# A change to a kernel

A Trainium2 kernel in raw Bass. Each change is traced through the code before it is run; then its result is given, and at the end why.

## The inputs

From the reference program:

~~~python
kernel_name = 'mk_seq_postln_d1_jaxref_r8_0b10b1'
~~~

The reference program's inputs, by name, type and shape:

~~~text
L0_attn_x: float32 [4, 1024, 128]
L0_attn_W_qkv: float32 [128, 3072]
L0_attn_W_f: float32 [64, 64]
L0_attn_b_f: float32 [64]
L0_attn_W_out: float32 [1024, 128]
L0_attn_b_out: float32 [128]
L0_ffn_W_exp: float32 [128, 512]
L0_ffn_b_exp: float32 [512]
L0_ffn_up_weights: float32 [9, 256, 2, 2]
L0_ffn_up_bias: float32 [512]
L0_ffn_down_weights: float32 [9, 256, 2, 2]
L0_ffn_W_con: float32 [512, 128]
L0_ffn_b_con: float32 [128]
L0_ffn_down_bias: float32 [128]
~~~

## The kernel

This version passes the check below. Parts that the changes do not touch are left out, as marked.

~~~python
import concourse.bass as bass
from concourse import mybir
from contextlib import ExitStack
def postln_linear_attention_butterfly_ffn_kernel(
    nc: bass.Bass,
    x: bass.AP,
    W_qkv: bass.AP,
    W_f: bass.AP,
    b_f: bass.AP,
    W_out: bass.AP,
    b_out: bass.AP,
    W_exp: bass.AP,
# ... lines 13 to 20 left out
):
# ... lines 22 to 25 left out
    BATCH, N, C = x.shape
    D = W_f.shape[0]
    HD = W_out.shape[0]
    HID = W_exp.shape[1]
    STAGES = up_weights.shape[0]
    PAIRS = HD // 128
    TILES = N // 128
    CH = 512
    CHUNKS = N // CH
    STEPS = CHUNKS * PAIRS
    QUADS = CH // 128
    QT = N // 4
    HT = HID // 128
    ALLCH = BATCH * CHUNKS
# ... lines 40 to 43 left out
    out_view = out.rearrange("b (h t p) c -> (b h) p t c", p=128, h=CHUNKS)
    ctx = ExitStack()
    with ctx:
# ... lines 47 to 59 left out
        wdn_h = sb("wdn_h", [128, HT, 128], fp32r)
        wdn_l = sb("wdn_l", [128, HT, 128], fp32r)
# ... lines 62 to 74 left out
        bcon_col = sb("bcon_col", [128, 1])
        bdn_raw = sb("bdn_raw", [128, 1])
        bdn_col = sb("bdn_col", [128, 1])
# ... lines 78 to 85 left out
        xT_h = sb("xT_h", [128, N], fp32r)
        xT_l = sb("xT_l", [128, N], fp32r)
        q = sb("q", [128, PAIRS, N])
# ... lines 89 to 93 left out
        ksum_cols = sb("ksum_cols", [128, PAIRS, 32])
        m_h = sb("m_h", [128, PAIRS, C], fp32r)
        m_l = sb("m_l", [128, PAIRS, C], fp32r)
# ... lines 97 to 103 left out
        x1 = sb("x1", [128, QUADS, C])
        x1T = sb("x1T", [128, BATCH * N])
        stats = sb("stats", [128, QUADS, 6])
        mean_var = sb("mean_var", [128, QUADS, 2])
        var_eps = sb("var_eps", [128, QUADS])
        rstd = sb("rstd", [128, QUADS])
        y_up = sb("y_up", [128, HID])
        y_bias = sb("y_bias", [1, HID])
        y_dn = sb("y_dn", [128, HID])
        coef_up = sb("coef_up", [128, 2 * HID])
        coef_dn = sb("coef_dn", [128, 2 * HID])
        term = sb("term", [128, 2, HID])
        bias_term = sb("bias_term", [1, 2, HID])
        coef_scratch = nc.dram_tensor("coef_scratch", [2, STAGES, 2 * HID], fp32, kind="Internal").ap()
        stats2 = sb("stats2", [128, QUADS, 6])
        mean_var2 = sb("mean_var2", [128, QUADS, 2])
        var_eps2 = sb("var_eps2", [128, QUADS])
        rstd2 = sb("rstd2", [128, QUADS])
        q_flat = q[:, :, :].rearrange("p a n -> p (a n)")
        wqkv_raw = q_flat[:, 0:3 * HD]
        wout_diag = q_flat[:, 3 * HD:5 * HD].rearrange("p (a h c) -> p a h c", a=PAIRS, h=2)
        wT = q_flat[:, 5 * HD:8 * HD]
        wcon_raw = attnT[:, :].rearrange("p (a c) -> p a c", a=HT)
        term_dve = [attnT[:, :], x1[:, :, :].rearrange("p t c -> p (t c)")]
        hid = [[k[:, 0, :], k[:, 1, :]], [kx[:, :], k_total[:, :]]]
        hid_h = [[k_h[:, 0, :], k_h[:, 1, :]],
                 [x_h[:, :, :].rearrange("p t c -> p (t c)"), x_l[:, :, :].rearrange("p t c -> p (t c)")]]
        hid_l = [[k_l[:, 0, :], k_l[:, 1, :]],
                 [wk_h[:, :], wk_l[:, :]]]
# ... lines 133 to 139 stand in the diff
        pc = pb("pc", [128, CH])
        pd = pb("pd", [128, CH])
        ring = [pz[:, 0:CH], pz[:, CH:2 * CH], pq[:, 0:CH], pq[:, CH:2 * CH]]
        early_ring = [pz[:, 0:CH], pz[:, CH:2 * CH], pa[:, CH:2 * CH]]
        xT_banks = [pz[:, 0:CH], pd[:, :]]
        s_wqkv = [sem(f"{n}_weights_loaded") for n in ("q", "k", "v")]
# ... lines 146 to 183 left out
        s_q = sem("q_relu")
# ... lines 185 to 207 left out
        s_x1 = sem("x1_done")
        s_x1t = sem("x1_transposed")
        s_x1c = sem("x1T_copied")
# ... lines 211 to 216 left out
        s_bc = sem("ffn_biases_done")
# ... lines 218 to 222 left out
        s_fxh = sem("ffn_x_hi")
        s_fxl = sem("ffn_x_lo")
        s_h = sem("hidden_projected")
        s_g = sem("hidden_gelu")
        s_gh = sem("hidden_hi")
        s_glp = sem("hidden_lo_pool")
        s_gld = sem("hidden_lo_dve")
        s_dp = sem("down_projected")
        s_y = sem("yT_done")
        s_yt = sem("y_transposed")
        s_st2 = sem("stats2_done")
# ... lines 234 to 237 left out
        s_out = sem("out_stored")
        HALF_STEPS = STEPS // 2
        HID_POOL = HT - 1
# ... lines 241 to 253 left out
        TURN_SLOT = TILES
        PART_SLOT = FIRST + 2
        PRE = 3
# ... lines 257 to 267 left out
        def _(sp):
            def column(dst, src):
                sp.dma_start(dst, src.rearrange("(p o) -> p o", o=1)).then_inc(s_bias, 16)
            def weights(part):
                cols = slice(part * HD, (part + 1) * HD)
                sp.dma_start(wqkv_raw[:, cols], W_qkv[:, cols]).then_inc(s_wqkv[part], 16)
            weights(1)
            sp.dma_start(xs[:, :, :], xs_view[0, :, :, :]).then_inc(s_xs, 16)
            sp.dma_start(bf_row[:, :], b_f.rearrange("(o n) -> o n", o=1).to_broadcast([128, D])).then_inc(s_bf, 16)
            weights(0)
            for h in range(2):
                sp.dma_start(bf_col[h * D:(h + 1) * D, :], b_f.rearrange("(p o) -> p o", o=1)).then_inc(s_bf, 16)
            weights(2)
            sp.wait_ge(s_zero, 1)
            wo = W_out.rearrange("(a h e) c -> h e a c", h=2, e=D)
            for h in range(2):
                sp.dma_start(wout_diag[h * D:(h + 1) * D, :, h, :], wo[h, :, :, :]).then_inc(s_wout, 16)
            sp.dma_start(y_up[:, :], W_exp).then_inc(s_wffn, 16)
            sp.dma_start(y_bias[:, :], b_exp.rearrange("(a n) -> a n", a=1)).then_inc(s_wffn, 16)
            sp.dma_start(wcon_raw, W_con.rearrange("(a p) c -> p a c", p=128)).then_inc(s_wffn, 16)
            def reorder(way, st):
                w = [up_weights, down_weights][way][st, :, :, :]
                src = w.rearrange("(hi lo) i j -> lo hi (i j)", lo=1 << st)
                dst = coef_scratch[way, st, :].rearrange("(lo hi f) -> lo hi f", lo=1 << st, f=4)
                sp.dma_start(dst, src).then_inc(s_order, 16)
            def load_up(n):
                if n:
                    sp.wait_ge(s_up, 3 * n)
                    sp.wait_ge(s_ub, 3 * n)
                row = coef_scratch[0, n, :].rearrange("(o n) -> o n", o=1)
                sp.dma_start(coef_up[:, :], row.to_broadcast([128, 2 * HID])).then_inc(s_cu, 16)
            def load_down(n):
                if n:
                    sp.wait_ge(s_dn, 3 * n)
                row = coef_scratch[1, STAGES - 1 - n, :].rearrange("(o n) -> o n", o=1)
                sp.dma_start(coef_dn[:, :], row.to_broadcast([128, 2 * HID])).then_inc(s_cd, 16)
            def reorder_steps(first, end):
# ... lines 305 to 307 left out
                sp.wait_ge(s_order, 32 * end)
# ... lines 309 to 315 left out
            column(bcon_col[:, :], b_con)
            column(bdn_raw[:, :], down_bias)
            for i in range(HT):
                column(bup_raw[:, i:i + 1], up_bias[i * 128:(i + 1) * 128])
            sp.dma_start(x_res[:, :, :], xs_view[0, :, :, :]).then_inc(s_xres, 16)
            def load_xs(b):
                sp.wait_ge(s_xTp, CHUNKS * b)
                sp.wait_ge(s_xh, b)
                sp.wait_ge(s_xl, b)
                sp.dma_start(xs[:, :, :], xs_view[b, :, :, :]).then_inc(s_xs, 16)
            load_xs(1)
            for n in range(2, PRE + 1):
                load_up(n)
                load_down(n)
            for b in range(BATCH - 1):
                if b + 2 < BATCH:
                    load_xs(b + 2)
                for n in range(PRE + PER_TURN * b + 1, PRE + PER_TURN * (b + 1) + 1):
                    if n < STAGES:
                        load_down(n)
                        load_up(n)
                    if n == PRE + PER_TURN * b + 1:
                        sp.wait_ge(s_x1p, CHUNKS * (b + 1))
# ... lines 339 to 345 stand in the diff
            g = nc.gpsimd
            g.memset(wf_diag[:, :], 0.0).then_inc(s_wfz, 1)
            g.memset(ident[:, :], 0.0).then_inc(s_const, 1)
            pool.wait_ge(s_const, 1)
            g.affine_select(out=ident[:, :], in_=ident[:, :], compare_op=ALU.not_equal, fill=1.0, base=0,
                            pattern=[[-1, 128]], channel_multiplier=1).then_inc(s_const, 1)
# ... lines 352 to 356 left out
            for part in range(2):
                for half in range(2):
                    rows = head_mask[half * D:(half + 1) * D, :, :]
                    g.affine_select(out=rows, in_=rows, compare_op=ALU.not_equal, fill=1.0,
                                    base=-half - 16 * part, pattern=[[-2, PAIRS], [1, 32]],
                                    channel_multiplier=0).then_inc(s_const, 1)
                    pool.wait_ge(s_const, 4 + 2 * part + half)
            def up_part(n, j):
                w = coef_up[:, :].rearrange("p (j i f) -> p i j f", i=2, f=2)
                y = y_up[:, :].rearrange("p (o j f) -> p o j f", o=1, f=2)
                if j < 2:
                    if j == 0:
                        pool.wait_ge(s_cu, 16 * (n + 1))
                    g.tensor_tensor(term[:, j, :].rearrange("p (i j) -> p i j", i=2), w[:, :, :, j],
                                    y[:, :, :, j].to_broadcast([128, 2, HID // 2]), ALU.mult).then_inc(s_up, 1)
                else:
                    pool.wait_ge(s_up, 3 * n + 2)
                    g.tensor_tensor(y_up[:, :], term[:, 0, :], term[:, 1, :], ALU.add).then_inc(s_up, 1)
# ... lines 375 to 378 left out
            def down_step(n):
                w = coef_dn[:, :].rearrange("p (j i f) -> p i j f", i=2, f=2)
                y = y_dn[:, :].rearrange("p (i j o) -> p i j o", i=2, o=1)
                pool.wait_ge(s_cd, 16 * (n + 1))
                pool.wait_ge(s_dn, 3 * n)
                for i in range(2):
                    g.tensor_tensor(term[:, i, :].rearrange("p (j f) -> p j f", f=2), w[:, i, :, :],
                                    y[:, i, :, :].to_broadcast([128, HID // 2, 2]), ALU.mult).then_inc(s_dn, 1)
                pool.wait_ge(s_dn, 3 * n + 2)
                g.tensor_tensor(y_dn[:, :], term[:, 0, :], term[:, 1, :], ALU.add).then_inc(s_dn, 1)
                pool.wait_ge(s_dn, 3 * n + 3)
# ... lines 390 to 392 left out
            def k_sum(b, s):
# ... lines 394 to 396 left out
                if s == 1:
                    if not isinstance(b, int):
                        pool.wait_ge(s_kcol, b)
                    g.tensor_tensor(k_total[:, :], k[:, 0, :], k[:, 1, :], ALU.add).then_inc(s_ks, 1)
                else:
                    pool.wait_ge(s_ks, b * SUMS + s - 1)
                    g.tensor_tensor(k_total[:, :], k_total[:, :], k[:, s % 2, :], ALU.add).then_inc(s_ks, 1)
            def qn_lo(b, a):
                if a % 2:
                    return
                pool.wait_ge(s_qnh, b * STEPS + a + 1)
                g.tensor_tensor(qn_l[:, a % 4, :], qn[:, a % 2, :], qn_h[:, a % 4, :].bitcast(fp32),
                                ALU.subtract).then_inc(s_qnlp, 1)
            def ln_rstd(c, ve, rs, mv, s_in, s_mid, s_done):
                pool.wait_ge(s_in, QUADS * (c + 1))
                g.tensor_tensor(ve, mv, ln_eps[:, :].to_broadcast([128, QUADS]), ALU.add).then_inc(s_mid, 1)
                pool.wait_ge(s_mid, c + 1)
                g.tensor_tensor(rs, ve, minus_half[:, :].to_broadcast([128, QUADS]), ALU.pow).then_inc(s_done, 1)
            def rstd_1(c):
                ln_rstd(c, var_eps[:, :], rstd[:, :], mean_var[:, :, 1], s_mv, s_ve, s_rs)
            def rstd_2(c):
                ln_rstd(c, var_eps2[:, :], rstd2[:, :], mean_var2[:, :, 1], s_mv2, s_ve2, s_rs2)
            def hidden_lo(c, r, tiles):
                for i in tiles:
                    pool.wait_ge(s_gh, 2 * c + i // 2 + 1)
                    g.tensor_tensor(tile_of(hid_l[r], i), tile_of(hid[r], i), tile_of(hid_h[r], i).bitcast(fp32),
                                    ALU.subtract).then_inc(s_glp, 1)
# ... lines 424 to 426 left out
            parts = [(n, j) for n in range(1, PRE) for j in range(3)]
# ... lines 428 to 431 left out
            with pool.Fori(0, BATCH - 1) as b:
                x_lo(b + 1)
                n = PRE + PER_TURN * b
                for s in range(SLOTS):
# ... lines 436 to 441 left out
                    if s == TURN_SLOT:
                        down_step(n)
                rstd_1(CHUNKS * b)
                up_step(n)
                rstd_1(CHUNKS * b + 1)
                for m in range(1, PER_TURN):
# ... lines 448 to 453 stand in the diff
                    hidden_lo(0, 0, [0, 1])
                if s == 3:
                    hidden_lo(0, 0, [2])
                if s == 4:
                    hidden_lo(1, 1, [0])
                if s == 5:
# ... lines 460 to 467 stand in the diff
            rstd_2(0)
            hidden_lo(2, 0, [2])
            def turn(c, r):
                hidden_lo(c + 1, 1 - r, [0])
                rstd_2(c - 1)
                hidden_lo(c + 1, 1 - r, range(1, HID_POOL))
# ... lines 474 to 480 stand in the diff
        def _(pe):
            t = nc.tensor
            def product(dst, pairs, start, stop):
                for n, (lhsT, rhs) in enumerate(pairs):
                    last = t.matmul(dst, lhsT, rhs, start=start and n == 0, stop=stop and n == len(pairs) - 1)
                return last
            def split(dst, lhs, rhs, start=True, stop=True):
                (lh, ll), (rh, rl) = lhs, rhs
                return product(dst, [(lh, rh), (lh, rl), (ll, rh)], start, stop)
            def transpose_tiles(dst, src):
                for i in range(QUADS):
                    last = t.transpose(dst[:, i * 128:(i + 1) * 128], src(i), ident[:, :])
                return last
# ... lines 494 to 497 left out
            def fold_wf(grp, dst):
                for i in range(4):
                    col = (grp * 4 + i) * 128
                    last = t.matmul(dst[:, i * 128:(i + 1) * 128], wT[:, col:col + 128], wf_diag[:, :],
                                    start=True, stop=True)
                last.then_inc(s_fold, 1)
# ... lines 504 to 507 left out
            def project_k(b, s):
                if s % QUADS == 0:
                    pe.wait_ge(s_xTh, CHUNKS * b + s // QUADS + 1)
                    pe.wait_ge(s_xTl, CHUNKS * b + s // QUADS + 1)
                tok = slice(s * 128, (s + 1) * 128)
                for half in range(2):
                    if s:
                        pe.wait_ge(s_kb, b * 2 * TILES + 2 * (s - 1) + half + 1)
                    cols = slice(half * CH, (half + 1) * CH)
                    split(pz[:, cols], (xT_h[:, tok], xT_l[:, tok]), (wk_h[:, cols], wk_l[:, cols])).then_inc(s_kp, 1)
            def add_kx(b, s):
                pe.wait_ge(s_kh, b * TILES + s + 1)
                pe.wait_ge(s_kl, b * TILES + s + 1)
                if s == 0:
                    pe.wait_ge(s_xh, b + 1)
                    pe.wait_ge(s_xl, b + 1)
                    if not isinstance(b, int):
                        pe.wait_ge(s_ml, b)
                for half in range(2):
                    cols = slice(half * CH, (half + 1) * CH)
                    last = split(pa[:, cols], (x_h[:, s, :], x_l[:, s, :]),
                                 (k_h[:, s % 2, cols], k_l[:, s % 2, cols]), s == 0, s == TILES - 1)
                last.then_inc(s_kxt, 1)
            def project_q(b, i):
                p, c = i // CHUNKS, i % CHUNKS
                if isinstance(b, int):
# ... lines 534 to 536 left out
                    elif i >= 2:
                        pe.wait_ge(s_q, i - 1)
                elif i == 0:
                    pe.wait_ge(s_kb, (b + 1) * 2 * TILES)
                elif i == EARLY_Q:
                    pe.wait_ge(s_qn, b * STEPS)
                elif 2 <= i < EARLY_Q:
                    pe.wait_ge(s_q, b * STEPS + i - 1)
                elif i >= EARLY_Q + 2:
                    pe.wait_ge(s_q, b * STEPS + i - 3)
                cols = slice(c * CH, (c + 1) * CH)
                split(q_bank(b, i), (wq_h[:, p, :], wq_l[:, p, :]), (xT_h[:, cols], xT_l[:, cols])).then_inc(s_qp, 1)
            def ksum(b):
                pe.wait_ge(s_kx, b + 1)
                pe.wait_ge(s_ks, SUMS * (b + 1))
                for p in range(PAIRS):
                    last = t.matmul(pa[:, p:p + 1], k_total[:, p * 128:(p + 1) * 128], ones[:, :],
                                    start=True, stop=True)
                last.then_inc(s_kcol, 1)
            def add_norm(b, p):
                if p == 0:
                    pe.wait_ge(s_kcm, b + 1)
                    if not isinstance(b, int):
                        pe.wait_ge(s_atc, CHUNKS * b)
                pe.wait_ge(s_q, b * STEPS + CHUNKS * (p + 1))
                for j in range(4):
                    last = t.matmul(pc[32 * j:32 * j + 32, 0:QT], ksum_cols[:, p, :],
                                    q[:, p, j * QT:(j + 1) * QT], start=p == 0, stop=p == PAIRS - 1)
                if p == PAIRS - 1:
                    last.then_inc(s_np, 1)
            def head_maps(b):
                pe.wait_ge(s_kx, b + 1)
                for p in range(PAIRS):
                    for h in range(2):
                        last = t.matmul(pa[h * D:(h + 1) * D, p * 128:(p + 1) * 128],
                                        kx[:, (2 * p + h) * D:(2 * p + h + 1) * D], vo[:, 2 * p + h, :],
                                        start=True, stop=True)
                last.then_inc(s_m, 1)
            def spread(b, a):
# ... lines 576 to 578 left out
                if a >= 2:
                    pe.wait_ge(s_qn, b * STEPS + a - 1)
# ... lines 581 to 583 left out
            def add_attn(b, a):
# ... lines 585 to 589 left out
                pe.wait_ge(s_qnh, b * STEPS + a + 1)
                wait_qn_lo(pe, b, a)
                split(pc[:, :], (m_h[:, p, :], m_l[:, p, :]), (qn_h[:, a % 4, :], qn_l[:, a % 4, :]),
                      p == 0, p == PAIRS - 1).then_inc(s_at, 1)
# ... lines 594 to 596 left out
            def transpose_x1(c, dst):
                pe.wait_ge(s_x1, c + 1)
                transpose_tiles(dst, lambda i: x1[:, i, :]).then_inc(s_x1t, 1)
# ... lines 600 to 625 left out
            for n, dst in enumerate([pq[:, 0:CH], pq[:, CH:], pc[:, :], pd[:, :]]):
                for i in range(2):
                    pair = 2 * n + i
                    col = 2 * HD + pair * 128
                    last = t.matmul(dst[:, i * 256:(i + 1) * 256], wT[:, col:col + 128],
                                    wout_diag[:, pair, :, :].rearrange("p h c -> p (h c)"), start=True, stop=True)
                last.then_inc(s_fold, 1)
            for s in range(2, TILES + 2):
# ... lines 634 to 637 left out
                if s == 2:
                    pe.wait_ge(s_wffn, 48)
                    transpose_tiles(pd, lambda i: wcon_raw[:, i, :]).then_inc(s_wct, 1)
                for i in first_q(s)[1:]:
                    project_q(0, i)
            project_q(0, STEPS - 2)
            ksum(0)
            project_q(0, STEPS - 1)
            for p in range(PAIRS - 1):
                add_norm(0, p)
            pe.wait_ge(s_wcc, 1)
            with t.Fori(0, BATCH - 1) as b:
                pe.wait_ge(s_q, b * STEPS + STEPS - 2)
                transpose_x(b + 1, xT_banks)
                add_norm(b, PAIRS - 1)
                head_maps(b)
                for s in range(SLOTS):
                    if s < TILES:
                        project_k(b + 1, s)
                    if s == TURN_SLOT:
                        transpose_attn(CHUNKS * b, pd)
# ... lines 659 to 679 left out
                for i in range(EARLY_Q, STEPS):
                    project_q(b + 1, i)
                    n = i - EARLY_Q
                    if n == 0:
                        transpose_x1(CHUNKS * b, pd)
                    if n == 1:
                        ksum(b + 1)
                    if n == 2:
                        pe.wait_ge(s_x1c, CHUNKS * b + 1)
                        transpose_attn(CHUNKS * b + 1, pd)
                    if n >= 3:
                        add_norm(b + 1, n - 3)
                    if i == STEPS - 2:
# ... lines 693 to 706 stand in the diff
                if i == 0:
                    pe.wait_ge(s_fxh, c + 1)
                    pe.wait_ge(s_fxl, c + 1)
                cols = slice(i * 128, (i + 1) * 128)
                tok = slice(r * CH, (r + 1) * CH)
                split(bank, (wup_h[:, cols], wup_l[:, cols]), (xT_h[:, tok], xT_l[:, tok])).then_inc(s_h, 1)
            def up(c, r):
                for i in range(HT):
                    pe.wait_ge(s_g, HT * (c - 1) + i + 1)
                    up_tile(c, r, i, ring[i])
            def early_up(u):
                n = len(early_ring)
                if u == 0:
                    pe.wait_ge(s_bc, 2)
# ... lines 721 to 723 left out
                    pe.wait_ge(s_wdh, 1)
                    pe.wait_ge(s_wdl, 1)
                if u == 2:
                    pe.wait_ge(s_mh, BATCH)
                    pe.wait_ge(s_ml, BATCH)
                if u >= n:
# ... lines 730 to 753 stand in the diff
                    spread(last_b, a)
                if s == COPY_SLOT:
                    transpose_attn(ALLCH - 2, pd)
                for u in ups[:1]:
                    early_up(u)
                for a in adds(s)[:1]:
                    add_attn(last_b, a)
# ... lines 761 to 764 left out
                for a in adds(s)[1:]:
                    add_attn(last_b, a)
            early_up(10)
            pe.wait_ge(s_qn, BATCH * STEPS)
            transpose_attn(ALLCH - 1, pq[:, 0:CH])
            transpose_x1(ALLCH - 2, pc)
            early_up(11)
            down_tile(1, 1, 0)
            down_tile(1, 1, 1)
# ... lines 774 to 781 stand in the diff
                    c = 2 * i + r
                    up(c + 1, 1 - r)
                    transpose_y(c - 1)
                    down(c, r)
# ... lines 786 to 794 stand in the diff
            act.wait_ge(s_wfz, 1)
            for h in range(2):
                act.dma_start(wf_diag[h * D:(h + 1) * D, h * D:(h + 1) * D], W_f).then_inc(s_wf, 16)
            a_.activation(warm[0:D, :], wf_diag[0:D, D:D + 1], ACT.Copy)
            def hi(dst, src, done):
                a_.activation(dst, src, ACT.Copy).then_inc(done, 1)
            def wT_copy(n, grp, bank):
                act.wait_ge(s_wT, n)
                a_.activation(wT[:, grp * CH:(grp + 1) * CH], bank, ACT.Copy).then_inc(s_wTa, 1)
            def xT_hi(b, c, bank):
                act.wait_ge(s_xTp, CHUNKS * b + c + 1)
                hi(xT_h[:, c * CH:(c + 1) * CH], bank, s_xTh)
            def x_hi(b):
                hi(x_h[:, :, :], xs[:, :, :], s_xh)
# ... lines 809 to 812 left out
            def k_hi(b, s):
# ... lines 814 to 816 left out
                hi(k_h[:, s % 2, :], k[:, s % 2, :], s_kh)
            def kx_copy(b):
                act.wait_ge(s_kxt, TILES * (b + 1))
                a_.activation(kx[:, :], pa[:, :], ACT.Copy).then_inc(s_kx, 1)
            def q_relu(b, i):
                p, c = i // CHUNKS, i % CHUNKS
                act.wait_ge(s_qp, b * STEPS + i + 1)
                if not isinstance(b, int):
                    act.wait_ge(s_qn, (b - 1) * STEPS + c * PAIRS + p + 1)
                a_.activation(q[:, p, c * CH:(c + 1) * CH], q_bank(b, i), ACT.Relu, bias=bf_col[:, :])\
                    .then_inc(s_q, 1)
            def qn_hi(b, a):
                act.wait_ge(s_qn, b * STEPS + a + 1)
                if a >= 4:
                    act.wait_ge(s_at, b * STEPS + a - 3)
                hi(qn_h[:, a % 4, :], qn[:, a % 2, :], s_qnh)
            def attn_copy(c):
                act.wait_ge(s_at, PAIRS * (c + 1))
                a_.activation(attnT[:, :], pc[:, :], ACT.Identity, bias=bout_col[:, :]).then_inc(s_atc, 1)
            def tokens(c):
                return x1T[:, c * CH:(c + 1) * CH] if isinstance(c, int) else x1T[:, bass.ds(c * CH, CH)]
            def x1T_copy(c, bank):
                act.wait_ge(s_x1t, c + 1)
                a_.activation(tokens(c), bank, ACT.Copy).then_inc(s_x1c, 1)
            def m_hi(b):
                act.wait_ge(s_m, b + 1)
                hi(m_h[:, :, :].rearrange("p a c -> p (a c)"), pa[:, :], s_mh)
            def norm_eps(b):
                act.wait_ge(s_np, b + 1)
                a_.activation(recip[:, :], pc[:, 0:QT], ACT.Copy, bias=NORM_EPS).then_inc(s_ne, 1)
            def recip_hi(b):
                act.wait_ge(s_r, b + 1)
                hi(recip_h[:, :], recip[:, :], s_rh)
            wT_copy(1, 2, pz[:, 0:CH])
            xT_hi(0, 0, pa[:, 0:CH])
# ... lines 852 to 867 left out
            for n, bank in [(0, pq[:, 0:CH]), (2, pc[:, :])]:
                act.wait_ge(s_fold, 5 + n)
                a_.activation(vo_flat[:, n * CH:(n + 1) * CH], bank, ACT.Copy).then_inc(s_voa, 1)
            k_hi(0, 1)
            act.wait_ge(s_fold, 8)
            for s in range(2, TILES + 2):
# ... lines 874 to 878 left out
                if s == 2:
                    act.wait_ge(s_wct, 1)
                    a_.activation(y_dn[:, :], pd[:, :], ACT.Copy).then_inc(s_wcc, 1)
                for i in first_q(s)[1:]:
                    q_relu(0, i)
                if s == 4:
                    act.wait_ge(s_row, 2)
                    hi(select[:, :, :], row_head[:, :].rearrange("p (h o) -> p h o", o=1)
# ... lines 887 to 892 left out
            q_relu(0, STEPS - 2)
            q_relu(0, STEPS - 1)
            act.wait_ge(s_bias, 16 * (3 + HT))
            with a_.Fori(0, BATCH - 1) as b:
# ... lines 897 to 917 left out
                kx_copy(b + 1)
                attn_copy(CHUNKS * b + 1)
                for i in range(EARLY_Q, STEPS):
                    q_relu(b + 1, i)
                    if i == EARLY_Q:
                        x1T_copy(CHUNKS * b, pd[:, :])
# ... lines 924 to 933 stand in the diff
                    act.wait_ge(s_glp, HID_POOL * (c - 1))
                    act.wait_ge(s_gld, c - 1)
                a_.activation(tile_of(hid[r], i), bank, ACT.Gelu, bias=bup_col[:, i:i + 1]).then_inc(s_g, 1)
                if i % 2:
                    act.wait_ge(s_g, HT * c + i + 1)
                    if i == 1 and (not isinstance(c, int) or c >= 2):
                        act.wait_ge(s_dp, c - 1)
                    hi(hid_h[r][i // 2], hid[r][i // 2], s_gh)
            def gelu(c, r):
                for i in range(HT):
                    gelu_tile(c, r, i, ring[i])
            def early_gelu(u):
                gelu_tile(u // HT, u // HT % 2, u % HT, early_ring[u % len(early_ring)])
            norm_eps(last_b)
# ... lines 948 to 958 stand in the diff
                for a in spreads(s):
                    qn_hi(last_b, a)
                if s == COPY_SLOT - 1:
# ... lines 962 to 979 stand in the diff
        def _(dve):
            v = nc.vector
            def lo(dst, src, high, done):
                v.tensor_tensor(dst, src, high.bitcast(fp32), ALU.subtract).then_inc(done, 1)
            def wT_copy(n, grp, bank):
                dve.wait_ge(s_wT, n)
                v.tensor_copy(wT[:, grp * CH:(grp + 1) * CH], bank).then_inc(s_wTd, 1)
            def xT_lo(b, c, bank):
                dve.wait_ge(s_xTh, CHUNKS * b + c + 1)
                cols = slice(c * CH, (c + 1) * CH)
                lo(xT_l[:, cols], bank, xT_h[:, cols], s_xTl)
            def k_bias(b, s):
                for half in range(2):
# ... lines 993 to 996 left out
                    if half == 0 and s < 2 and not isinstance(b, int):
                        dve.wait_ge(s_ks, b * SUMS)
                        dve.wait_ge(s_kl, b * TILES)
                    cols = slice(half * CH, (half + 1) * CH)
                    v.tensor_tensor(k[:, s % 2, cols].rearrange("p (h d) -> p h d", d=D),
                                    pz[:, cols].rearrange("p (h d) -> p h d", d=D),
                                    bf_row[:, :].rearrange("p (o d) -> p o d", o=1).to_broadcast([128, CH // D, D]),
                                    ALU.add).then_inc(s_kb, 1)
            def k_lo(b, s):
                dve.wait_ge(s_kh, b * TILES + s + 1)
                lo(k_l[:, s % 2, :], k[:, s % 2, :], k_h[:, s % 2, :], s_kl)
            def normalise_q(b, a):
                c, p = a // PAIRS, a % PAIRS
                dve.wait_ge(s_rb, b * STEPS + a + 1)
                if a >= 2:
                    wait_qn_lo(dve, b, a - 2)
                v.tensor_tensor(qn[:, a % 2, :], q[:, p, c * CH:(c + 1) * CH], pq[:, (a % 2) * CH:(a % 2 + 1) * CH],
                                ALU.mult).then_inc(s_qn, 1)
            def qn_lo(b, a):
                dve.wait_ge(s_qnh, b * STEPS + a + 1)
                lo(qn_l[:, a % 4, :], qn[:, a % 2, :], qn_h[:, a % 4, :], s_qnld)
            def add_x(b, c, bank):
# ... lines 1019 to 1023 left out
                v.tensor_tensor(x1[:, :, :], bank.rearrange("p (t c) -> p t c", t=QUADS),
                                x_res[:, c * QUADS:(c + 1) * QUADS, :], ALU.add).then_inc(s_x1p, 1)
            def norm_stats_1(b, c):
                n = CHUNKS * b + c
                dve.wait_ge(s_x1p, n + 1)
                for i in range(QUADS):
                    v.bn_stats(stats[:, i, :], x1[:, i, :]).then_inc(s_st, 1)
                dve.wait_ge(s_st, QUADS * (n + 1))
                v.memset(scratch[:, :], 0.0)
                for i in range(QUADS):
                    v.bn_aggr(mean_var[:, i, :], stats[:, i, :]).then_inc(s_mv, 1)
            def layer_norm_1(b, c, bank):
                add_x(b, c, bank)
                norm_stats_1(b, c)
            def layer_norm_1_end(b, c):
                dve.wait_ge(s_rs, CHUNKS * b + c + 1)
                for i in range(QUADS):
                    ins = v.tensor_scalar(x1[:, i, :], x1[:, i, :], mean_var[:, i, 0:1], rstd[:, i:i + 1],
                                          ALU.subtract, ALU.mult)
                ins.then_inc(s_x1, 1)
            def bias_step(n):
                w = coef_up[0:1, :].rearrange("p (j i f) -> p i j f", i=2, f=2)
                y = y_bias[:, :].rearrange("p (o j f) -> p o j f", o=1, f=2)
                dve.wait_ge(s_cu, 16 * (n + 1))
                for f in range(2):
                    v.tensor_tensor(bias_term[:, f, :].rearrange("p (i j) -> p i j", i=2), w[:, :, :, f],
                                    y[:, :, :, f].to_broadcast([1, 2, HID // 2]), ALU.mult).then_inc(s_ub, 1)
                dve.wait_ge(s_ub, 3 * n + 2)
                v.tensor_tensor(y_bias[:, :], bias_term[:, 0, :], bias_term[:, 1, :], ALU.add).then_inc(s_ub, 1)
                dve.wait_ge(s_ub, 3 * n + 3)
            def down_step(n):
                w = coef_dn[:, :].rearrange("p (j i f) -> p i j f", i=2, f=2)
                y = y_dn[:, :].rearrange("p (i j o) -> p i j o", i=2, o=1)
                dve.wait_ge(s_wcc, 1)
                dve.wait_ge(s_cd, 16 * (n + 1))
                for i in range(2):
                    v.tensor_tensor(term_dve[i].rearrange("p (j f) -> p j f", f=2), w[:, i, :, :],
                                    y[:, i, :, :].to_broadcast([128, HID // 2, 2]), ALU.mult).then_inc(s_dn, 1)
                dve.wait_ge(s_dn, 3 * n + 2)
                v.tensor_tensor(y_dn[:, :], term_dve[0], term_dve[1], ALU.add).then_inc(s_dn, 1)
                dve.wait_ge(s_dn, 3 * n + 3)
            def m_lo(b):
                dve.wait_ge(s_mh, b + 1)
                lo(m_l[:, :, :].rearrange("p a c -> p (a c)"), pa[:, :],
                   m_h[:, :, :].rearrange("p a c -> p (a c)"), s_ml)
            def ksum_mask(b):
                dve.wait_ge(s_kcol, b + 1)
                v.tensor_tensor(ksum_cols[:, :, :], head_mask[:, :, :],
                                pa[:, 0:PAIRS].rearrange("p (a o) -> p a o", o=1).to_broadcast([128, PAIRS, 32]),
                                ALU.mult).then_inc(s_kcm, 1)
            def reciprocal(b):
                dve.wait_ge(s_ne, b + 1)
                v.reciprocal(recip[:, :], recip[:, :]).then_inc(s_r, 1)
            def recip_split(b, c):
                dve.wait_ge(s_rh, b + 1)
                for j in range(2 * c, 2 * c + 2):
                    rows = slice(32 * j, 32 * j + 32)
                    v.scalar_tensor_tensor(recip_parts[rows, j * QT:(j + 1) * QT], recip_h[rows, :].bitcast(fp32),
                                           part_b[rows, :], recip[rows, :], ALU.mult, ALU.add).then_inc(s_rp, 1)
            v.memset(wout_diag, 0.0).then_inc(s_zero, 1)
            wT_copy(2, 3, pz[:, CH:])
            xT_lo(0, 0, pa[:, 0:CH])
            for half, bank in enumerate([pc, pd]):
                cols = slice(half * CH, (half + 1) * CH)
                dve.wait_ge(s_wh, half + 1)
                lo(wk_l[:, cols], bank[:, :], wk_h[:, cols], s_wl)
            wT_copy(4, 1, pq[:, CH:])
            dve.wait_ge(s_bf, 48)
            k_bias(0, 0)
            xT_lo(0, 1, pa[:, CH:])
            wq_lf = wq_l[:, :, :].rearrange("p a m -> p (a m)")
            wq_hf = wq_h[:, :, :].rearrange("p a m -> p (a m)")
            for half, bank in enumerate([pc, pd]):
                cols = slice(half * CH, (half + 1) * CH)
                dve.wait_ge(s_wh, 3 + half)
                lo(wq_lf[:, cols], bank[:, :], wq_hf[:, cols], s_wl)
            wT_copy(6, 5, pq[:, CH:])
            k_bias(0, 1)
            vo_flat = vo[:, :, :].rearrange("p a m -> p (a m)")
            for n, bank in [(1, pq[:, CH:]), (3, pd[:, :])]:
                dve.wait_ge(s_fold, 5 + n)
                v.tensor_copy(vo_flat[:, n * CH:(n + 1) * CH], bank).then_inc(s_vod, 1)
            k_lo(0, 0)
            dve.wait_ge(s_const, 2)
            v.reduce_sum(row_head[:, :], ident[:, :].rearrange("p (k i) -> p i k", i=16),
                         axis=mybir.AxisListType.X).then_inc(s_row, 1)
            part_cols = ident[:, :].rearrange("p (k b i) -> p b k i", b=2, i=16)[:, 1, :, :]
            v.reduce_sum(row_part[:, :], part_cols, axis=mybir.AxisListType.XY).then_inc(s_row, 1)
            dve.wait_ge(s_wffn, 48)
            for s in range(2, TILES + 1):
# ... lines 1114 to 1123 stand in the diff
            with v.Fori(0, BATCH - 1) as b:
                xT_lo(b + 1, 0, xT_banks[0])
                reciprocal(b)
                for s in range(SLOTS):
                    if s < TILES:
                        k_bias(b + 1, s)
                    for a in spreads(s - 1)[1:]:
# ... lines 1131 to 1145 left out
                    if s == TURN_SLOT:
                        layer_norm_1(b, 0, pd[:, :])
                layer_norm_1_end(b, 0)
                ksum_mask(b + 1)
                layer_norm_1(b, 1, pd[:, :])
                bias_step(PRE + PER_TURN * b)
                layer_norm_1_end(b, 1)
                for n in range(1, PER_TURN):
                    bias_step(PRE + PER_TURN * b + n)
# ... lines 1155 to 1199 stand in the diff
                for a in spreads(s):
                    normalise_q(last_b, a)
                if s == PART_SLOT:
# ... lines 1203 to 1241 stand in the diff
def kernel(**inputs):
    import numpy as _np
    import concourse.bacc as _bacc
    from concourse import mybir as _mybir
    from concourse.bass_utils import run_bass_kernel_spmd as _run
    nc = _bacc.Bacc("TRN2", target_bir_lowering=False, num_devices=1)
    arrays, args = {}, []
# ... lines 1249 to 1257 left out
~~~

## The check

Each version is built for the chip and then run in the instruction-level simulator with its race detector on. The run must end, and the outputs must be finite and agree with the reference within bounds. A version can fail by a data race, a semaphore race, a deadlock, NaN or inf, wrong values, a read of memory that it has not written, or a refusal by the build. The simulator fills memory that was never written with NaN and refuses most reads of bytes that still belong to an earlier tile.

## Change 1, to the kernel above

~~~diff
--- before.py
+++ after.py
@@ -133,7 +133,7 @@
         def tile_of(pairs, i):
             return pairs[i // 2][:, (i % 2) * CH:(i % 2 + 1) * CH]
         yT = y_up[:, :]
-        y_out = y_dn[:, :].rearrange("p (t c) -> p t c", t=QUADS)
+        y_out = [term[:, r, :].rearrange("p (t c) -> p t c", t=QUADS) for r in range(2)]
         pz = pb("pz", [128, 2 * CH])
         pa = pb("pa", [128, 2 * CH])
         pq = pb("pq", [128, 2 * CH])
@@ -339,7 +339,7 @@
                         sp.dma_start(x_res[:, :, :], xs_view[b + 1, :, :, :]).then_inc(s_xres, 16)
             for c in range(ALLCH):
                 sp.wait_ge(s_yo, c + 1)
-                sp.dma_start(out_view[c, :, :, :], y_out).then_inc(s_out, 16)
+                sp.dma_start(out_view[c, :, :, :], y_out[c % 2]).then_inc(s_out, 16)
             sp.wait_ge(s_out, 16 * ALLCH)
         @block.gpsimd
         def _(pool):
@@ -448,6 +448,8 @@
                     down_step(n + m)
                     up_step(n + m)
             for s in range(FIRST, SLOTS):
+                if s == TURN_SLOT:
+                    rstd_1(ALLCH - 2)
                 for a in spreads(s):
                     qn_lo(BATCH - 1, a)
                 if s == 2:
@@ -460,8 +462,6 @@
                     hidden_lo(1, 1, [1])
                 if s == 6:
                     hidden_lo(1, 1, [2])
-                if s == TURN_SLOT:
-                    rstd_1(ALLCH - 2)
             hidden_lo(2, 0, [0])
             rstd_1(ALLCH - 1)
             hidden_lo(2, 0, [1])
@@ -474,7 +474,9 @@
             with pool.Fori(1, ALLCH // 2 - 1) as i:
                 for r in range(2):
                     turn(2 * i + r, r)
-            turn(ALLCH - 2, 0)
+            hidden_lo(ALLCH - 1, 1, [0])
+            rstd_2(ALLCH - 3)
+            hidden_lo(ALLCH - 1, 1, [2])
             rstd_2(ALLCH - 2)
             rstd_2(ALLCH - 1)
         @block.tensor
@@ -693,14 +695,13 @@
                         transpose_x1(CHUNKS * b + 1, pd)
                 pe.wait_ge(s_x1c, CHUNKS * (b + 1))
             last_b = BATCH - 1
-            pe.wait_ge(s_q, last_b * STEPS + STEPS - 2)
+            add_norm(last_b, PAIRS - 1)
+            head_maps(last_b)
             pe.wait_ge(s_ub, 3 * STAGES)
             for i in range(HT):
                 last = t.matmul(pz[:, i:i + 1], y_bias[:, i * 128:(i + 1) * 128], ones[0:1, :],
                                 start=True, stop=True)
             last.then_inc(s_bT, 1)
-            add_norm(last_b, PAIRS - 1)
-            head_maps(last_b)
             pe.wait_ge(s_dn, 3 * STAGES)
             transpose_tiles(pz[:, CH:], lambda i: y_dn[:, i * 128:(i + 1) * 128]).then_inc(s_wdt, 1)
             def up_tile(c, r, i, bank):
@@ -730,24 +731,30 @@
                     pe.wait_ge(s_g, u - n + 1)
                 up_tile(u // HT, u // HT % 2, u % HT, early_ring[u % n])
             def down_tile(c, r, i):
-                if i == 0 and (not isinstance(c, int) or c):
+                last_one = isinstance(c, int) and c == ALLCH - 1
+                bank = pa[:, CH:] if last_one else pa[:, 0:CH]
+                if i == 0 and (not isinstance(c, int) or c) and not last_one:
                     pe.wait_ge(s_y, c)
-                if i < HID_POOL:
+                if last_one and i % 2:
+                    pe.wait_ge(s_gld, c + i // 2 + 1)
+                elif last_one:
+                    pe.wait_ge(s_glp, HID_POOL * c + i // 2 + 1)
+                elif i < HID_POOL:
                     pe.wait_ge(s_glp, HID_POOL * c + i + 1)
                 else:
                     pe.wait_ge(s_gld, c + 1)
-                last = split(pa[:, 0:CH], (wdn_h[:, i, :], wdn_l[:, i, :]),
+                last = split(bank, (wdn_h[:, i, :], wdn_l[:, i, :]),
                              (tile_of(hid_h[r], i), tile_of(hid_l[r], i)), i == 0, i == HT - 1)
                 if i == HT - 1:
                     last.then_inc(s_dp, 1)
             def down(c, r):
                 for i in range(HT):
                     down_tile(c, r, i)
-            def transpose_y(c):
+            def transpose_y(c, bank=pd):
                 pe.wait_ge(s_y, c + 1)
-                if not isinstance(c, int) or c:
+                if bank is pd and (not isinstance(c, int) or c):
                     pe.wait_ge(s_yo, c)
-                transpose_tiles(pd, lambda i: yT[:, i * 128:(i + 1) * 128]).then_inc(s_yt, 1)
+                transpose_tiles(bank, lambda i: yT[:, i * 128:(i + 1) * 128]).then_inc(s_yt, 1)
             for s in range(FIRST, SLOTS):
                 ups = LAST_UP.get(s, [])
                 for a in spreads(s):
@@ -774,8 +781,7 @@
             transpose_y(0)
             down_tile(1, 1, 2)
             down_tile(1, 1, 3)
-            transpose_x1(ALLCH - 1, pq[:, CH:])
-            pe.wait_ge(s_x1c, ALLCH)
+            transpose_x1(ALLCH - 1, pc)
             pe.wait_ge(s_g, HT * 3 - 2)
             with t.Fori(1, ALLCH // 2 - 1) as i:
                 for r in range(2):
@@ -786,9 +792,10 @@
             up(ALLCH - 1, 1)
             transpose_y(ALLCH - 3)
             down(ALLCH - 2, 0)
-            transpose_y(ALLCH - 2)
             down(ALLCH - 1, 1)
-            transpose_y(ALLCH - 1)
+            transpose_y(ALLCH - 2, pc)
+            pe.wait_ge(s_g, HT * ALLCH)
+            transpose_y(ALLCH - 1, pz)
         @block.scalar
         def _(act):
             a_ = nc.scalar
@@ -924,10 +931,6 @@
                     if i == STEPS - 2:
                         x1T_copy(CHUNKS * b + 1, pd[:, :])
             last_b = BATCH - 1
-            def ffn_x_hi(c, r):
-                if not isinstance(c, int) or c >= 2:
-                    act.wait_ge(s_h, HT * (c - 1))
-                hi(xT_h[:, r * CH:(r + 1) * CH], tokens(c), s_fxh)
             def gelu_tile(c, r, i, bank):
                 act.wait_ge(s_h, HT * c + i + 1)
                 if i == 0 and (not isinstance(c, int) or c >= 2):
@@ -948,11 +951,9 @@
             act.wait_ge(s_up, 3 * STAGES)
             hi(wup_h[:, :], y_up[:, :], s_wuh)
             recip_hi(last_b)
-            ffn_x_hi(0, 0)
             m_hi(last_b)
             act.wait_ge(s_wdt, 1)
             hi(wdn_h[:, :, :].rearrange("p a c -> p (a c)"), pz[:, CH:], s_wdh)
-            ffn_x_hi(1, 1)
             a_.activation(warm[0:D, :], wf_diag[0:D, D:D + 1], ACT.Gelu)
             act.wait_ge(s_bc, 2)
             for s in range(FIRST, SLOTS):
@@ -962,18 +963,13 @@
                     attn_copy(ALLCH - 2)
                 for u in LAST_UP.get(s, []):
                     early_gelu(u)
-                if s == 3:
-                    ffn_x_hi(2, 0)
-                if s == 6:
-                    ffn_x_hi(3, 1)
             attn_copy(ALLCH - 1)
             early_gelu(10)
             x1T_copy(ALLCH - 2, pc[:, :])
             early_gelu(11)
-            x1T_copy(ALLCH - 1, pq[:, CH:])
+            x1T_copy(ALLCH - 1, pc[:, :])
             with a_.Fori(1, ALLCH // 2 - 1) as i:
                 for r in range(2):
-                    ffn_x_hi(2 * i + r + 2, r)
                     gelu(2 * i + r + 1, 1 - r)
             gelu(ALLCH - 1, 1)
         @block.vector
@@ -1114,10 +1110,12 @@
                 if s < TILES:
                     k_bias(0, s)
                 k_lo(0, s - 1)
-                if s % 2 == 0 and s // 2 <= PRE:
+                if s % 2 == 0 and s // 2 < PRE:
                     bias_step(s // 2 - 1)
-                if s % 2 and s // 2 <= PRE:
+                if s % 2 and s // 2 < PRE:
                     down_step(s // 2 - 1)
+            bias_step(PRE - 1)
+            down_step(PRE - 1)
             dve.wait_ge(s_const, 7)
             ksum_mask(0)
             dve.wait_ge(s_part, 2)
@@ -1155,45 +1153,51 @@
             last_b = BATCH - 1
             def tokens(c):
                 return x1T[:, c * CH:(c + 1) * CH] if isinstance(c, int) else x1T[:, bass.ds(c * CH, CH)]
-            def ffn_x_lo(c, r):
+            def split_x1(c, r):
+                cols = slice(r * CH, (r + 1) * CH)
+                dve.wait_ge(s_x1c, c + 1)
+                if not isinstance(c, int) or c >= 2:
+                    dve.wait_ge(s_h, HT * (c - 1))
+                v.tensor_copy(xT_h[:, cols], tokens(c)).then_inc(s_fxh, 1)
                 dve.wait_ge(s_fxh, c + 1)
-                lo(xT_l[:, r * CH:(r + 1) * CH], tokens(c), xT_h[:, r * CH:(r + 1) * CH], s_fxl)
+                lo(xT_l[:, cols], tokens(c), xT_h[:, cols], s_fxl)
+            def hidden_lo_tile(c, r, i):
+                dve.wait_ge(s_gh, 2 * c + i // 2 + 1)
+                lo(tile_of(hid_l[r], i), tile_of(hid[r], i), tile_of(hid_h[r], i), s_gld)
             def hidden_lo(c, r):
-                for i in range(HID_POOL, HT):
-                    dve.wait_ge(s_gh, 2 * (c + 1))
-                    lo(tile_of(hid_l[r], i), tile_of(hid[r], i), tile_of(hid_h[r], i), s_gld)
-            def residual(c):
+                hidden_lo_tile(c, r, HT - 1)
+            def residual(c, bank=pa[:, 0:CH]):
                 dve.wait_ge(s_dp, c + 1)
-                v.scalar_tensor_tensor(yT, pa[:, 0:CH], bdn_col[:, :], tokens(c), ALU.add, ALU.add).then_inc(s_y, 1)
-            def layer_norm_2(c):
+                v.scalar_tensor_tensor(yT, bank, bdn_col[:, :], tokens(c), ALU.add, ALU.add).then_inc(s_y, 1)
+            def layer_norm_2(c, bank=pd):
                 dve.wait_ge(s_yt, c + 1)
                 for i in range(QUADS):
-                    v.bn_stats(stats2[:, i, :], pd[:, i * 128:(i + 1) * 128]).then_inc(s_st2, 1)
+                    v.bn_stats(stats2[:, i, :], bank[:, i * 128:(i + 1) * 128]).then_inc(s_st2, 1)
                 dve.wait_ge(s_st2, QUADS * (c + 1))
                 v.memset(scratch[:, :], 0.0)
                 for i in range(QUADS):
                     v.bn_aggr(mean_var2[:, i, :], stats2[:, i, :]).then_inc(s_mv2, 1)
-            def layer_norm_2_end(c):
+            def layer_norm_2_end(c, r, bank=pd):
                 dve.wait_ge(s_rs2, c + 1)
-                if not isinstance(c, int) or c:
-                    dve.wait_ge(s_out, 16 * c)
+                if not isinstance(c, int) or c >= 2:
+                    dve.wait_ge(s_out, 16 * (c - 1))
                 for i in range(QUADS):
-                    ins = v.tensor_scalar(y_out[:, i, :], pd[:, i * 128:(i + 1) * 128],
+                    ins = v.tensor_scalar(y_out[r][:, i, :], bank[:, i * 128:(i + 1) * 128],
                                           mean_var2[:, i, 0:1], rstd2[:, i:i + 1], ALU.subtract, ALU.mult)
                 ins.then_inc(s_yo, 1)
+            reciprocal(last_b)
+            v.tensor_tensor(bdn_col[:, :], bcon_col[:, :], bdn_raw[:, :], ALU.add).then_inc(s_bc, 1)
             dve.wait_ge(s_bT, 1)
             v.tensor_tensor(bup_col[:, :], bup_raw[:, :], pz[:, 0:HT], ALU.add).then_inc(s_bc, 1)
-            v.tensor_tensor(bdn_col[:, :], bcon_col[:, :], bdn_raw[:, :], ALU.add).then_inc(s_bc, 1)
-            reciprocal(last_b)
             dve.wait_ge(s_wuh, 1)
             lo(wup_l[:, :], y_up[:, :], wup_h[:, :], s_wul)
             recip_split(last_b, 0)
-            ffn_x_lo(0, 0)
+            split_x1(0, 0)
             m_lo(last_b)
             dve.wait_ge(s_wdh, 1)
             lo(wdn_l[:, :, :].rearrange("p a c -> p (a c)"), pz[:, CH:],
                wdn_h[:, :, :].rearrange("p a c -> p (a c)"), s_wdl)
-            ffn_x_lo(1, 1)
+            split_x1(1, 1)
             for s in range(FIRST, SLOTS):
                 for a in spreads(s - 1)[1:]:
                     qn_lo(last_b, a)
@@ -1203,39 +1207,40 @@
                     recip_split(last_b, 1)
                     hidden_lo(0, 0)
                 if s == 4:
-                    ffn_x_lo(2, 0)
+                    split_x1(2, 0)
                 if s == 6:
                     hidden_lo(1, 1)
                 if s == 7:
-                    ffn_x_lo(3, 1)
+                    split_x1(3, 1)
                     add_x(last_b, 0, pd[:, :])
                     norm_stats_1(last_b, 0)
                 if s == 8:
                     residual(0)
-                    layer_norm_1_end(last_b, 0)
+            layer_norm_1_end(last_b, 0)
             layer_norm_1(last_b, 1, pq[:, 0:CH])
             layer_norm_2(0)
             layer_norm_1_end(last_b, 1)
             hidden_lo(2, 0)
             residual(1)
-            layer_norm_2_end(0)
+            layer_norm_2_end(0, 0)
             with v.Fori(1, ALLCH // 2 - 1) as i:
                 for r in range(2):
                     c = 2 * i + r
-                    ffn_x_lo(c + 2, r)
+                    split_x1(c + 2, r)
                     layer_norm_2(c - 1)
                     hidden_lo(c + 1, 1 - r)
                     residual(c)
-                    layer_norm_2_end(c - 1)
+                    layer_norm_2_end(c - 1, 1 - r)
             layer_norm_2(ALLCH - 3)
-            hidden_lo(ALLCH - 1, 1)
+            hidden_lo_tile(ALLCH - 1, 1, 1)
+            layer_norm_2_end(ALLCH - 3, 1)
+            hidden_lo_tile(ALLCH - 1, 1, 3)
             residual(ALLCH - 2)
-            layer_norm_2_end(ALLCH - 3)
-            layer_norm_2(ALLCH - 2)
-            residual(ALLCH - 1)
-            layer_norm_2_end(ALLCH - 2)
-            layer_norm_2(ALLCH - 1)
-            layer_norm_2_end(ALLCH - 1)
+            layer_norm_2(ALLCH - 2, pc)
+            residual(ALLCH - 1, pa[:, CH:])
+            layer_norm_2_end(ALLCH - 2, 0, pc)
+            layer_norm_2(ALLCH - 1, pz)
+            layer_norm_2_end(ALLCH - 1, 1, pz)
 _INS = ['L0_attn_x', 'L0_attn_W_qkv', 'L0_attn_W_f', 'L0_attn_b_f', 'L0_attn_W_out', 'L0_attn_b_out',
         'L0_ffn_W_exp', 'L0_ffn_b_exp', 'L0_ffn_up_weights', 'L0_ffn_up_bias', 'L0_ffn_down_weights',
         'L0_ffn_W_con', 'L0_ffn_b_con', 'L0_ffn_down_bias']
~~~

### Trace

1. Hunks in order:
- `y_out` moves from `y_dn` to the two halves of `term`, and the store uses `y_out[c % 2]`.
- Pool moves `rstd_1(ALLCH - 2)` to the start of slot `TURN_SLOT`. Its last turn loses tile 1 of `hidden_lo`.
- PE drops a wait on `s_q`, moves `add_norm`/`head_maps` ahead of the bias matmuls, and gives the last `down_tile` the bank `pa[:, CH:]`. The last two `transpose_y` use `pc` and `pz`.
- PE moves `transpose_x1(ALLCH - 1, ...)` from `pq[:, CH:]` to `pc` and removes `pe.wait_ge(s_x1c, ALLCH)`.
- ACT loses `ffn_x_hi`, and its last `x1T_copy` reads `pc`.
- DVE gains `split_x1`, moves the steps for `PRE - 1`, reorders its setup, and waits `s_out` for `16 * (c - 1)`. Its tail uses `pc`, `pz` and `pa[:, CH:]`.

2. Last `down_tile`. Let c = ALLCH-1. Pool has made 3c increments of `s_glp` before, then runs tiles 0 and 2, reaching 3c+1 and 3c+2. PE waits `HID_POOL * c + i // 2 + 1`, which is 3c+1 for i=0 and 3c+2 for i=2. DVE has made c increments of `s_gld`, then tiles 1 and 3 give c+1 and c+2, and PE waits for the same. The counts agree. `pa[:, CH:]` was last read by gelu 11, long before.

3. Tail banks. `transpose_y(ALLCH - 1, pz)` writes `pz[:, 0:CH]` after `pe.wait_ge(s_g, HT * ALLCH)`, so every gelu read has ended. `residual(ALLCH - 1)` overwrites `yT` after `layer_norm_2(ALLCH - 2, pc)` has waited `s_yt` for ALLCH-1, so the transpose of the old `yT` is complete.

4. Moved bias matmuls. Is `pz` free without the `s_q` wait for STEPS-2? `add_norm(last_b, PAIRS - 1)` waits `s_q` for `b * STEPS + CHUNKS * PAIRS`, which is all STEPS, a stronger condition. It closes.

5. `split_x1(0, 0)` on DVE overwrites `xT_h`, which `project_q` reads. DVE first passes `reciprocal(last_b)`, which waits `s_ne`; that comes from ACT after `s_np`, which comes from PE's `add_norm` behind all the projections. For c≥2 it waits `s_h` for HT*(c-1), the end of the up projection of chunk c-2. The subtraction waits `s_fxh`. This is ordered.

6. The new `pc` use. PE issues, in order: `transpose_x1(ALLCH - 2, pc)`, `early_up(11)`, `down_tile(1, 1, 0)`, `(1,1,1)`, `transpose_y(0)`, `(1,1,2)`, `(1,1,3)`, `transpose_x1(ALLCH - 1, pc)`. ACT issues `attn_copy`, `early_gelu(10)`, `x1T_copy(ALLCH - 2, pc[:, :])`, `early_gelu(11)`, `x1T_copy(ALLCH - 1, ...)`. The second transpose overwrites what the first ACT copy reads. Does something make PE follow that copy?
- `early_up(11)` waits `s_g` for 11-3+1 = 9, which is gelu 8.
- The down tiles wait `s_glp` up to 6 and `s_gld` 2, all from chunk 1's hidden tiles.
- `transpose_y(0)` waits `s_y` for 1.
- `transpose_x1(ALLCH - 1)` waits `s_x1` for ALLCH, from DVE's `layer_norm_1_end(last_b, 1)`.

7. Following that last wait back: DVE waits `s_rs` for ALLCH from Pool's `rstd_1(ALLCH - 1)`. Pool has done `hidden_lo(2, 0, [0])` before it, waiting `s_gh` for 2*2+0+1 = 5, which ACT makes after gelu 9. `hidden_lo(2, 0, [2])`, which needs `s_gh` 6 and so gelu 11, comes later on Pool. DVE's `layer_norm_2(0)` waits `s_yt` 1 from PE. DVE's own `hidden_lo(2, 0)` follows `layer_norm_1_end(last_b, 1)`. No printed chain reaches past gelu 9 on ACT, while the copy sits after gelu 10. The waits at the head of `add_x` and inside `transpose_attn` are left out; the latter runs on PE before the first `pc` transpose, so it cannot cover the copy. Formerly the two transposes had different banks.

8. The removed `pe.wait_ge(s_x1c, ALLCH)` also covered the ring change. `early_ring` places gelu 9 in `pz[:, 0:CH]`, gelu 10 in `pz[:, CH:]`, and gelu 11 in `pa[:, CH:]`. PE keeps `pe.wait_ge(s_g, HT * 3 - 2)`, which is 10, so gelu 9 is complete. The first loop trip, c=2, runs `up(3, 1)`:
- i=0 waits 4*2+1 = 9 and writes `ring[0]` = `pz[:, 0:CH]`; the earlier 10 suffices.
- i=1 waits 10 and writes `ring[1]` = `pz[:, CH:]`. Gelu 10 reads that bank and brings `s_g` to 11.

So the write is one count short. The old wait on `s_x1c` stood behind gelu 11 on ACT and closed it. `s_fxh` and `s_fxl` for 4 come from `split_x1(3, 1)` in slot 7 and add nothing. A second PE write is therefore unordered with an ACT read of the same bank. The Trainium skill's PSUM page says such a meeting of engines in one bank and quadrant is not arbitrated and is an error.

9. Output stores. For chunk c, DVE waits `s_out` for 16*(c-1) before rewriting the half stored by chunk c-2. Store c-1 may also be in flight, on the same semaphore. At c=2 the wait is 16, and partial increments of stores 0 and 1 can fill it together. The skill's DMA page warns of exactly this for two DMAs sharing a semaphore. This is a second kind of fault, a semaphore race, met later, inside the loop.

10. `term` as output. Pool's last `up_step` and `down_step` precede PE's waits on `s_ub` and `s_dn` and ACT's `s_up` wait, so `term` is free by the first `layer_norm_2_end`. Moving `bias_step(PRE - 1)` and `down_step(PRE - 1)` keeps the order 0, 1, 2. Row loads for n=3 wait `s_ub` and `s_dn` of 9, supplied before DVE's loop.

11. Weighing: the arithmetic and counts look sound, so wrong values or a hang are unlikely. The earliest fault is the `pc` rewrite in step 6, followed by the `pz[:, CH:]` rewrite in step 8, then the shared `s_out`. On typical timing the accesses may lie apart, but nothing printed orders them, so a race detector should report a data race first. The left-out lines of `add_x` could cover step 6 only by waiting on ACT's copy or on something that follows it. The forecast is a data race.

Verdict before the run: it fails with a data race (chance of passing: 13 in 100).

### Result

The version failed with a data race.

~~~text
PsumBankConflict: PSUM bank conflict (core 0): PE WRITE(pc) and the earlier Activation READ(pc) both use PSUM bank 6, partitions 0-31, and nothing orders them: the earlier instruction is Activation instruction #270 and engine PE is only synchronized with Activation instructions through #268.
Prior Instruction I-2385 : ACT Activation wait:S[x1_transposed]>=7 out=[dt.float32@x1T_set+3072:[[4096, 128], [1, 512]]] in=[dt.float32@pc_set:[[512, 128], [1, 512]], 0, 1, 0] func=ActivationFunctionType.Copy  update:S[x1T_copied]++1
Current Instruction I-1675 :  PE Matmult wait:S[x1_done]>=8 out=[dt.float32@pc_set:[[512, 128], [1, 128]]] in=[dt.float32@ident_set:[[128, 128], [1, 128]], dt.float32@x1_set:[[512, 128], [1, 128]]] start_tensor_calc=True stop_tensor_calc=True is_transpose=True tile_size=(128, 128) tile_position=(0, 0) 
~~~

## Trying a fix

Step 6 found it. ACT #270 is `x1T_copy(ALLCH - 2, pc[:, :])`; the PE write is `transpose_x1(ALLCH - 1, pc)`, whose `s_x1` wait for 8 carries PE only through #268. Step 8's count on `s_g` and step 9's shared `s_out` need mending too.

~~~diff
--- before.py
+++ after.py
@@ -340,4 +340,6 @@
             for c in range(ALLCH):
                 sp.wait_ge(s_yo, c + 1)
+                if c:
+                    sp.wait_ge(s_out, 16 * c)
                 sp.dma_start(out_view[c, :, :, :], y_out[c % 2]).then_inc(s_out, 16)
             sp.wait_ge(s_out, 16 * ALLCH)
@@ -782,6 +784,7 @@
             down_tile(1, 1, 2)
             down_tile(1, 1, 3)
+            pe.wait_ge(s_x1c, ALLCH - 1)
             transpose_x1(ALLCH - 1, pc)
-            pe.wait_ge(s_g, HT * 3 - 2)
+            pe.wait_ge(s_g, HT * 3 - 1)
             with t.Fori(1, ALLCH // 2 - 1) as i:
                 for r in range(2):
~~~

PE now waits for the first `pc` copy, and `s_g` 11 names gelu 10 before `pz[:, CH:]` is rewritten. Both come from ACT work whose PE inputs were already issued, so no cycle forms. SP issues store c only after `16 * c`, so its increments follow those that DVE's wait for `16 * (c - 1)` counts, and the two `term` halves still alternate. The remaining risk is a fault in the tail or in left-out lines. Chance of passing: 85 in 100.

The patched version passed the check.

The run confirms that the three waits together pass; it tested none of them alone, and the patched version was not run on a chip. The patch cures the `pc` race. The new `s_x1c` wait already stands behind gelu 10 on ACT, so raising the `s_g` count to `HT * 3 - 1` adds no order. SP's wait gives up having two output stores in flight, while the two `term` halves still alternate.

## Why change 1 failed

Two engines that touch one PSUM bank and the same partitions need an order between them; the message states the rule. In the kernel before the change the second transpose wrote `pq[:, CH:]`, another bank, so the copy out of `pc` needed no such wait.

By the skill's PSUM page the chip neither arbitrates nor stalls. An overlap raises an error and can return wrong data, and a PE write that lands before the copy would lose the chunk's tokens. A chip would be harmed whenever timing lets them meet (not run).

The trace in hindsight. The forecast was right. Steps 6 and 7 decided it: they name the pair that the message reports, and they follow `s_x1` back only as far as gelu 9. One support in step 10 does not hold: `s_ub` counts DVE's `bias_step` and says nothing about Pool's last `up_step` and `down_step`; `s_dn` and `s_up` carry that order.

Step 7 left open only the left-out lines of `add_x`, since it had excluded `transpose_attn` by PE's own order. The message settles that they do not cover the copy.

Step 8's second race holds on the printed code: `up(3, 1)` at i=1 waits for 10, while gelu 10 makes 11 (not run).

Step 9's shared `s_out` was not reached by the failing run. With DMAs sharing a semaphore, an increment that a `wait_ge` did not count is safe only when it is ordered after the wait or after the increments that the wait counted. In the failing version store c-1 had neither order. In the patched version SP waits for `16 * c` before each store after the first, which supplies the second (the failure itself not run).

To carry over. When a change moves a transpose or matmul output into a PSUM bank that another engine still drains, look for a wait that orders the new write after that drain. It may name the drain's own semaphore, a later compute instruction of the draining engine, or a chain through other engines that starts at one of these. When it also deletes a wait, list every other bank reuse that the wait had ordered.
